# A change to a kernel

A Trainium2 kernel in raw Bass. Each change is traced through the code before it is run; then its result is given, and at the end why.

## The inputs

From the reference program:

~~~python
kernel_name = 'mk_seq_preln_d1_jaxref_r2_18dd4c'
_drawn_inputs = setup_inputs
def setup_inputs(seed: int=0):
    np.random.seed(seed)
    _w = jnp.asarray
    def _L0_attn_setup():
        import jax, jax.numpy as jnp
        import numpy as np
        N_HEADS = 16
        WINDOW = 128
        def _sliding_window_bias(seq_len: int) -> jnp.ndarray:
            i = jnp.arange(seq_len)[:, None]
            j = jnp.arange(seq_len)[None, :]
            allowed = jnp.abs(i - j) <= WINDOW
            return jnp.where(allowed, 0.0, -jnp.inf).astype(jnp.float32)
        key = jax.random.key(seed)
        ks = jax.random.split(key, 6)
        B, S, D = (2, 1024, 512)
        std = 0.02
        x = jax.random.normal(ks[0], (B, S, D), dtype=jnp.float32)
        wq = jax.random.normal(ks[1], (D, D), dtype=jnp.float32) * std
        wk = jax.random.normal(ks[2], (D, D), dtype=jnp.float32) * std
        wv = jax.random.normal(ks[3], (D, D), dtype=jnp.float32) * std
        wo = jax.random.normal(ks[4], (D, D), dtype=jnp.float32) * std
        bq = jnp.zeros((D,), jnp.float32)
        bk = jnp.zeros((D,), jnp.float32)
        bv = jnp.zeros((D,), jnp.float32)
        bo = jnp.zeros((D,), jnp.float32)
        return {'x': x, 'wq': wq, 'bq': bq, 'wk': wk, 'bk': bk, 'wv': wv, 'bv': bv, 'wo': wo, 'bo': bo}
    _L0_attn_in = _L0_attn_setup()
    def _L0_ffn_setup():
        import jax, jax.numpy as jnp
        import numpy as np
        IN_FEATURES = 512
        OUT_FEATURES = 512
        B, S = (8, 2048)
        key = jax.random.key(seed)
        kx, kw = jax.random.split(key)
        x = jax.random.normal(kx, (B, S, IN_FEATURES), dtype=jnp.float32)
        weight = jax.random.normal(kw, (OUT_FEATURES, IN_FEATURES), dtype=jnp.float32) * 0.1
        bias = jnp.zeros((OUT_FEATURES,), dtype=jnp.float32)
        return {'x': x, 'weight': weight, 'bias': bias}
    _L0_ffn_in = _L0_ffn_setup()
    _d = {'L0_attn_x': _L0_attn_in['x'], 'L0_attn_wq': _L0_attn_in['wq'], 'L0_attn_bq': _L0_attn_in['bq'], 'L0_attn_wk': _L0_attn_in['wk'], 'L0_attn_bk': _L0_attn_in['bk'], 'L0_attn_wv': _L0_attn_in['wv'], 'L0_attn_bv': _L0_attn_in['bv'], 'L0_attn_wo': _L0_attn_in['wo'], 'L0_attn_bo': _L0_attn_in['bo'], 'L0_ffn_weight': _L0_ffn_in['weight'], 'L0_ffn_bias': _L0_ffn_in['bias']}
    _x0 = _d['L0_attn_x']
    _d['L0_attn_x'] = jax.random.normal(jax.random.fold_in(jax.random.key(seed), 1), (4, 2048, 512), dtype=_x0.dtype)
    del _x0
    return _d
def setup_inputs(seed=0):
    import zlib
    import numpy as np
    out = dict(_drawn_inputs(seed))
    spreads = {'L0_attn_bq': (0.0, 0.8),
     'L0_attn_bk': (0.0, 0.8),
     'L0_attn_bv': (0.0, 0.1),
     'L0_attn_bo': (0.0, 0.1),
     'L0_ffn_bias': (0.0, 0.1)}
    factors = {'L0_attn_wq': 7.621, 'L0_attn_wk': 7.45, 'L0_attn_wv': 3.438}
    for name, (base, spread) in spreads.items():
        noise = np.random.default_rng([zlib.crc32(name.encode()), seed]).standard_normal(out[name].shape)
        drawn = base * np.exp(spread * noise) if base else spread * noise
        out[name] = jnp.asarray(drawn.astype(out[name].dtype))
    for name, factor in factors.items():
        out[name] = (out[name] * factor).astype(out[name].dtype)
    return out
~~~

## The kernel

This version passes the check below. Parts that the changes do not touch are left out, as marked.

~~~python
from contextlib import ExitStack
import concourse.bass as bass
from concourse import mybir
F32 = mybir.dt.float32
F32R = mybir.dt.float32r
BF16 = mybir.dt.bfloat16
ALU = mybir.AluOpType
ACT = mybir.ActivationFunctionType
AX_X = mybir.AxisListType.X
P = 128
BATCH, SEQ, D = 4, 2048, 512
HEADS = 16
DH = D // HEADS
SCALE = DH ** -0.5
EPS = 1e-5
KT = D // P
GROUPS = D // P
HG = P // DH
ROWS = BATCH * SEQ
BLOCKS = ROWS // P
CB = 4
CHUNKS = BLOCKS // CB
CHUNK = CB * P
SLOTS = CB * GROUPS
RING = 2 * CB
WIN = 3 * P
SEQ_CHUNKS = SEQ // CHUNK
PAIRS = 4
YR = 2 * PAIRS
AHEAD = 4
MASKED = -1e30
FAR = 3e38
ROUND = 1.5 * 2.0 ** 23
QMAX, QMIN = 127.0, -128.0
PLAN = {0: ["Q2"], 1: ["Q3"], 2: ["X0", "O"], 3: ["X1", "V0"], 4: ["X2", "V1"], 5: ["X3", "K0"], 6: ["O"],
        7: ["K1"], 8: ["K2"], 9: ["K3"], 10: ["O"], 11: ["V2"], 12: ["V3"], 13: ["Q0"], 14: ["O"], 15: ["Q1"]}
HEAD = ["wk", "wv", "X0", "X1", "X2", "X3", "wq", "K0", "K1", "K2", "K3", "Q0", "Q1", "wo", "V0", "V1", "V2", "V3"]
HEAD_START = [name for name in HEAD if name[0] != "w"]
WEIGHTS = [name[1] for name in HEAD if name[0] == "w"]
LAST_PLAN = {9: "W0", 11: "W1", 12: "W2", 13: "W3"}
def step_units(first, last):
    out = []
    for s in range(SLOTS):
        for u in PLAN[s]:
            kind, i = u[0], int(u[1:] or 0)
            if kind == "O" and first and s < GROUPS:
                continue
            if last and not (kind == "O" or (kind == "Q" and i >= 2)):
                continue
            out.append((s, kind, i))
        if last and s in LAST_PLAN:
            out.append((s, "W", int(LAST_PLAN[s][1:])))
    return out
FULL = step_units(False, False)
WITH_HI = "X"
HI_FULL = sum(k in WITH_HI for _, k, _ in FULL)
def preln_block_kernel(nc, x, wq, bq, wk, bk, wv, bv, wo, bo, wf, bf, out):
# ... lines 58 to 61 left out
    with ctx:
        def sb(name, shape, dt):
            return ctx.enter_context(nc.sbuf_tensor(name, shape, dt))
        def sem(name):
            return ctx.enter_context(nc.semaphore(name))
# ... lines 67 to 73 left out
        v = sb("v", [P, RING, D], F32)
        probs = sb("probs", [P, 2 * HG, WIN], F32)
        PT_W = HG * WIN + P
        probs_t = sb("probs_t", [P, 2, PT_W], F32)
        att = sb("att", [P, 2, GROUPS, P], F32)
        att_hi = sb("att_hi", [P, GROUPS, P], F32R)
        att_lo = sb("att_lo", [P, GROUPS, P], F32R)
# ... lines 81 to 88 left out
        ident_b = sb("ident_b", [P, P], BF16)
        mask = sb("mask", [P, WIN], BF16)
        neg_max = sb("neg_max", [P, 2 * HG], F32)
        row_sum = sb("row_sum", [P, 2 * HG], F32)
        inv_sum = sb("inv_sum", [P, 2, HG], F32)
        spread = sb("spread", [P, 2, HG, DH], F32)
        bn = sb("bn", [P, 2, 6], F32)
        bn_x1 = sb("bn_x1", [P, 2, 6], F32)
# ... lines 97 to 108 left out
        banks = [ctx.enter_context(nc.psum_tensor(f"bank{i}", [P, 512], F32)) for i in range(8)]
        scores = banks[0:4]
        t_bank = banks[4:6]
        o_bank = banks[6]
        pj = banks[7]
        head_bank = [banks[7], banks[6], banks[5], banks[4]]
# ... lines 115 to 137 left out
        out_even = sem("out_even")
        out_odd = sem("out_odd")
        pv_done = sem("pv_done")
        att_done = sem("att_done")
        att_high = sem("att_high")
        att_low = sem("att_low")
# ... lines 144 to 166 left out
        def count(value):
            return max(value, 0) if isinstance(value, int) else value
        def hold(eng):
            eng.sem_inc(held)
        UNIT0 = len(HEAD_START) - 1
        HI0 = sum(u[0] in WITH_HI for u in HEAD_START)
        def units(c, first, last):
            lst, hi = [], 0
            base = UNIT0 + c * len(FULL) + (1 if first else 0)
            for j, (s, kind, i) in enumerate(step_units(first, last)):
                lst.append((s, kind, i, base + j, HI0 + c * HI_FULL + hi))
                hi += kind in WITH_HI
            return lst
        def out_unit(c, first, last, s):
            return next(u for t, kind, _, u, _ in units(c, first, last) if t == s and kind == "O")
        def steps(eng, step):
            step(0, 0, True, False, 0)
            step(1, 1, False, False, 1)
            with eng.Fori(0, (CHUNKS - 4) // SEQ_CHUNKS) as t:
                for i in range(2, 2 + SEQ_CHUNKS):
                    step(t * SEQ_CHUNKS + i, i % 2, False, False, i % SEQ_CHUNKS)
            step(CHUNKS - 2, 0, False, False, SEQ_CHUNKS - 2)
            step(CHUNKS - 1, 1, False, True, SEQ_CHUNKS - 1)
        def seen(phase, s):
            q = s // GROUPS
            if s < 0:
                phase, q = (phase - 1) % SEQ_CHUNKS, CB - 1
            return (1 if phase == 0 and q == 0 else 0), (2 if phase == SEQ_CHUNKS - 1 and q == CB - 1 else 3)
        END = (0, 2)
        stage = [probs[:, :, :].rearrange("p a b -> p (a b)")[:, 0:KT * D].rearrange("p (t n) -> p t n", t=KT),
                 probs_t[:, :, :].rearrange("p a b -> p (a b)")[:, 0:KT * D].rearrange("p (t n) -> p t n", t=KT)]
        weights = {"q": wq, "k": wk, "v": wv, "o": wo}
        NW = len(weights)
# ... lines 200 to 202 left out
        y_in = [y_in_pair[i // 2][:, i % 2, :] for i in range(YR)]
        y_t = [probs_t[:, :, :].rearrange("p a b -> p (a b)")[:, i * D:(i + 1) * D] for i in range(4)]
        y_base_pair = [v[:, 2 * i:2 * i + 2, :] for i in range(PAIRS)]
        y_base = [v[:, i, :] for i in range(YR)]
        int_rows, int_cols = (att[:, i, :, :].rearrange("p g r -> p (g r)").bitcast(BF16).rearrange("p (i n) -> p i n", i=2)
                              for i in range(2))
        y_bank_t = [scores[i][:, 0:D // 2].bitcast(BF16) for i in range(2)]
        y_bank_m = [scores[2 + i] for i in range(2)]
        def previous_out(c, first, last, q):
            if q > 0:
                if first and q == 1:
                    return 0
                return out_unit(c, first, last, (q - 1) * GROUPS + 2) + 1
            if isinstance(c, int) and c == 0:
                return 0
            if isinstance(c, int) and c == CHUNKS:
                return out_unit(CHUNKS - 1, False, True, SLOTS - 2) + 1
            place = [j for j, (s, kind, _) in enumerate(FULL) if kind == "O"][-1]
            return UNIT0 + (c - 1) * len(FULL) + place + 1
        block = ctx.enter_context(nc.Block())
        @block.sync
        def _(sp):
            def load_x(c):
                sp.dma_start(x_in[:, :, :], x_blocks[:, bass.ds(c * CB, CB), :]).then_inc(x_loaded, 16)
            def load_res(b, parity):
                sp.dma_start(x_res[:, parity, :], x_blocks[:, bass.ds(b, 1), :]).then_inc(res_loaded[parity], 16)
# ... lines 229 to 242 left out
            def load_y(p, i):
                sp.dma_start(y_in_pair[i], out_blocks[:, bass.ds(p * 2, 2), :]).then_inc(y_loaded[i], 16)
            def store_x1(b, parity, done):
                sp.wait_ge(unit_free, done + 1)
                sp.dma_start(out_blocks[:, bass.ds(b, 1), :], x_res[:, parity, :]).then_inc(x1_stored[parity], 16)
            def step(c, half, first, last, phase):
                us = units(c, first, last)
                for s, kind, i, u, _ in us:
                    if kind == "X" and i == CB - 1:
                        sp.wait_ge(unit_done, u + 1)
                        if isinstance(c, int) and c + 2 >= CHUNKS:
                            sp.dma_start(wf_stage[:, :, :], wf.rearrange("(t p) n -> p t n", p=P)).then_inc(wf_loaded, 16)
                        else:
                            load_x(c + 2)
                    if kind == "W" and i == KT - 1:
                        sp.wait_ge(unit_done, u + 1)
                        load_y(0, 0)
                        load_y(1, 1)
                    if kind == "O":
                        q = s // GROUPS
                        parity = (q + 1) % 2
                        b = c * CB - 1 + q
                        store_x1(b, parity, u)
                        if not (first and q == 1):
                            sp.wait_ge(x1_stored[1 - parity], half_count(b, 1 - parity))
                        sp.wait_ge(x1_done, count(b))
                        load_res(b + 1, 1 - parity)
            def half_count(b, parity):
                if isinstance(b, int):
                    return 8 * (b + 1 if parity == 0 else b)
                return b * 8 + (8 if parity == 0 else 0)
            steps(sp, step)
            store_x1(BLOCKS - 1, 1, UNIT0 + (CHUNKS - 1) * len(FULL) + len(step_units(False, True)))
# ... lines 276 to 280 left out
            def store_y(p, i):
                sp.wait_ge(y_done, p * 2 + 2)
                sp.dma_start(out_blocks[:, bass.ds(p * 2, 2), :], y_base_pair[i]).then_inc(y_stored[i], 16)
# ... lines 284 to 296 left out
        def _(pool):
            n_const = 0
            def made(ins):
                nonlocal n_const
                n_const += 1
                ins.then_inc(consts, 1)
            def rstd(k):
                pool.wait_ge(stat_done, (k + 1) * CB)
                hold(pool)
                nc.gpsimd.tensor_scalar(ln_stat[:, :, 1], ln_stat[:, :, 1], EPS, None, ALU.add).then_inc(eps_done, 1)
                pool.wait_ge(eps_done, k + 1)
                nc.gpsimd.tensor_tensor(ln_rstd[:, :], ln_stat[:, :, 1], minus_half[:, :],
                                        ALU.pow).then_inc(rstd_done, 1)
# ... lines 310 to 322 left out
            made(nc.gpsimd.affine_select(out=mask[:, 0:P], in_=mask[:, 0:P], compare_op=ALU.is_ge, fill=MASKED,
                                         base=0, pattern=[[1, P]], channel_multiplier=-1))
            made(nc.gpsimd.affine_select(out=mask[:, 2 * P:WIN], in_=mask[:, 2 * P:WIN], compare_op=ALU.is_ge,
                                         fill=MASKED, base=0, pattern=[[-1, P]], channel_multiplier=1))
            pool.wait_ge(consts, n_const)
            made(nc.gpsimd.tensor_copy(ident_b[:, :], ident[:, :]))
            assert n_const == N_CONST
            def residual(b, parity):
                pool.wait_ge(res_loaded[parity], (b + 2 - parity) * 8 if isinstance(b, int) else b * 8 + (16 - 8 * parity))
                nc.gpsimd.tensor_tensor(x_res[:, parity, :], x_res[:, parity, :], bias_o[:, :],
                                        ALU.add).then_inc(res_ready, 1)
            rstd(1)
            pool.wait_ge(b_loaded, 5 * 16)
            def x1_power(k, lo, n):
                e = bass.ds(k * CB + lo, n)
                pool.wait_ge(stat_kept, k + 1)
                hold(pool)
                nc.gpsimd.tensor_tensor(peak[:, 0, e], stats[:, e, 1], epsilon[:, 0:n], ALU.add).then_inc(x1_var, 1)
                pool.wait_ge(x1_var, k + 1)
                nc.gpsimd.tensor_tensor(rstd1[:, e], peak[:, 0, e], minus_half[:, 0:n], ALU.pow).then_inc(x1_rstd, 1)
            def low(b, parity, u_before):
                pool.wait_ge(att_high, b + 1)
                pool.wait_ge(unit_done, u_before)
                nc.gpsimd.tensor_tensor(att_lo[:, :, :], att[:, parity, :, :], att_hi[:, :, :].bitcast(F32),
                                        ALU.subtract).then_inc(att_low, 1)
            def repeat(n, parity):
                pool.wait_ge(inv_done, n + 1)
                pool.wait_ge(turned, count((n - 1) * HG))
                hold(pool)
                nc.gpsimd.tensor_copy(spread[:, parity, :, :], inv_sum[:, parity, :].unsqueeze(2).to_broadcast([P, HG, DH])
                                      ).then_inc(spread_done, 1)
            def step(c, half, first, last, phase):
                us = units(c, first, last)
                for s in range(SLOTS):
                    q = s // GROUPS
                    if s == 12 and not (isinstance(c, int) and c + 2 >= CHUNKS):
                        rstd(c + 2)
                    if not (first and s == 0):
                        repeat(c * SLOTS + s - 1, (s - 1) % 2)
                    if s % GROUPS == 1 and not (first and q == 0):
                        b = c * CB - 1 + q
                        low(b, (q + 1) % 2, previous_out(c, first, last, q))
                    if s % GROUPS == 0:
                        if not (first and q == 0):
                            residual(c * CB - 1 + q, (q + 1) % 2)
                    if s == 3 and not first:
                        x1_power(c - 1, *((1, CB - 1) if isinstance(c, int) and c == 1 else (0, CB)))
                    if last and s == 7:
                        pool.wait_ge(w_sums, 1)
                        nc.gpsimd.partition_all_reduce(small[:, 1:2], small[:, 0:1], P,
                                                       bass.bass_isa.ReduceOp.add).then_inc(w_sums, 1)
# ... lines 374 to 378 left out
            def biased(i, t):
                pool.wait_ge(y_loaded[i], t * 16 + 16)
                if not isinstance(t, int):
                    pool.wait_ge(y_stored[i], t * 16)
                nc.gpsimd.tensor_tensor(y_base_pair[i], y_in_pair[i], bias_f[:, :].unsqueeze(1).to_broadcast([P, 2, D]),
                                        ALU.add).then_inc(y_biased, 1)
            pool.wait_ge(pv_done, BLOCKS * GROUPS)
            biased(0, 0)
            x1_power(CHUNKS, 0, 1)
# ... lines 388 to 395 left out
        def _(act):
            def high(kind, i, u, hi_no, half, pj=pj):
                act.wait_ge(unit_done, u + 1)
                if kind == "X":
                    nc.scalar.copy(xt_hi[:, :, i * P:(i + 1) * P],
                                   pj[:, :].rearrange("p (t r) -> p t r", t=KT)).then_inc(unit_high, 1)
                else:
                    to, bias = ((queries_t[:, i, :], bias_q) if kind == "Q" else
                                (keys_t[:, i, half * CHUNK:(half + 1) * CHUNK], bias_k))
                    nc.scalar.activation(to, pj[:, :], ACT.Identity, bias=bias[:, i:i + 1]).then_inc(unit_free, 1)
            r = u = hi = 0
            for name in HEAD:
                if name[0] == "w":
                    for t in range(KT):
                        act.wait_ge(w_turned, r + 1)
                        nc.scalar.copy(w_hi[name[1]][:, t, :], scores[r % 4][:, :]).then_inc(w_high, 1)
                        r += 1
                    continue
                if name[0] in WITH_HI:
                    high(name[0], int(name[1:]), u, hi, 0, head_bank[u % 4])
                    hi += 1
                u += 1
            act.wait_ge(consts, N_CONST)
            act.wait_ge(b_loaded, 5 * 16)
            def copy_even(n, parity, h, keys):
                act.wait_ge(turned, n * HG + h + 1)
                if h == 0:
                    act.wait_ge(pv_done, count(n - 1))
                nc.scalar.copy(probs_t[:, parity, h * WIN + keys[0] * P:h * WIN + keys[1] * P],
                               t_bank[0][:, keys[0] * P:keys[1] * P]).then_inc(out_even, 1)
            def slot(n, parity, has_previous, early, keys, keys_before):
                if has_previous:
                    copy_even(n - 1, 1 - parity, 0, keys_before)
                for kind, i, u, hi_no in early:
                    high(kind, i, u, hi_no, None)
                if has_previous:
                    copy_even(n - 1, 1 - parity, 2, keys_before)
                for h in range(HG):
                    j = parity * HG + h
                    act.wait_ge(max_done, n * HG + h + 1)
                    cols = slice(keys[0] * P, keys[1] * P)
                    nc.scalar.activation(probs[:, j, cols], probs[:, j, cols], ACT.Exp, bias=neg_max[:, j:j + 1], scale=-1.0,
                                         accum_out=row_sum[:, j:j + 1]).then_inc(exp_done, 1)
            def att_split(b, parity, u_before):
                act.wait_ge(att_done, (b + 1) * GROUPS)
                act.wait_ge(unit_done, u_before)
                act.wait_ge(att_low, b)
                nc.scalar.copy(att_hi[:, :, :], att[:, parity, :, :]).then_inc(att_high, 1)
            def step(c, half, first, last, phase):
                us = units(c, first, last)
                for s in range(SLOTS):
                    early = [(kind, i, u, hi_no) for t, kind, i, u, hi_no in us if t == s and kind == "X"]
                    slot(c * SLOTS + s, s % 2, not (first and s == 0), early, seen(phase, s), seen(phase, s - 1))
                    q = s // GROUPS
                    if s % GROUPS == 1 and not (first and q == 0):
                        att_split(c * CB - 1 + q, (q + 1) % 2, previous_out(c, first, last, q))
                    for t, kind, i, u, hi_no in us:
                        if t == s and kind in "KQ":
                            high(kind, i, u, hi_no, 1 - half)
            steps(act, step)
            last_slot = BLOCKS * GROUPS - 1
            copy_even(last_slot, last_slot % 2, 0, END)
            copy_even(last_slot, last_slot % 2, 2, END)
            att_split(BLOCKS - 1, 1, previous_out(CHUNKS, False, True, 0))
            def integer(b, i4):
                act.wait_ge(y_round, b + 1)
                act.wait_ge(y_turned, count(b - 1))
                nc.scalar.activation(int_rows[:, i4 % 2, :], y_t[i4], ACT.Relu, bias=unround[:, :]).then_inc(y_int, 1)
            def copy_ints(b, i):
                act.wait_ge(y_turned, b + 1)
                act.wait_ge(y_mm, count(b - 1))
                nc.scalar.activation(int_cols[:, i, :], y_bank_t[i], ACT.Identity, bias=unshift[:, :]).then_inc(y_copied, 1)
            integer(0, 0)
            integer(1, 1)
            copy_ints(0, 0)
            integer(2, 2)
            copy_ints(1, 1)
            integer(3, 3)
            with act.Fori(0, BLOCKS // 4 - 1) as t:
                for i in range(4):
                    copy_ints(t * 4 + i + 2, i % 2)
# ... lines 477 to 480 left out
        def _(dve):
            def block_stats(i, k):
                nc.vector.bn_stats(bn[:, i % 2, :], x_in[:, i, :]).then_inc(bn_done, 1)
                dve.wait_ge(bn_done, k * CB + i + 1)
                hold(dve)
                nc.vector.bn_aggr(ln_stat[:, i, :], bn[:, i % 2, :]).then_inc(stat_done, 1)
            def norm(i, k):
                nc.vector.tensor_scalar(x_in[:, i, :], x_in[:, i, :], ln_stat[:, i, 0:1], ln_rstd[:, i:i + 1],
                                        ALU.subtract, ALU.mult).then_inc(normed, 1)
            dve.wait_ge(x_loaded, 16)
            for i in range(CB):
                block_stats(i, 0)
            def finish(kind, i, u, hi, half, chunk, pj=pj):
                if kind == "X":
                    dve.wait_ge(unit_high, hi + 1)
                    cols = xt_lo[:, :, i * P:(i + 1) * P]
                    nc.vector.tensor_tensor(cols, pj[:, :].rearrange("p (t r) -> p t r", t=KT),
                                            xt_hi[:, :, i * P:(i + 1) * P].bitcast(F32), ALU.subtract).then_inc(unit_free, 1)
                elif kind in "QK":
                    dve.wait_ge(unit_done, u + 1)
                    to, bias = ((queries_t[:, i, :], bias_q) if kind == "Q" else
                                (keys_t[:, i, half * CHUNK:(half + 1) * CHUNK], bias_k))
                    nc.vector.tensor_scalar(to, pj[:, :], bias[:, i:i + 1], None, ALU.add).then_inc(unit_free, 1)
                elif kind == "V":
                    dve.wait_ge(unit_done, u + 1)
                    nc.vector.tensor_tensor(v[:, half * CB + i, :], pj[:, :], bias_v[:, :], ALU.add).then_inc(unit_free, 1)
                elif kind == "W":
                    dve.wait_ge(unit_done, u + 1)
                    nc.vector.tensor_scalar(ternary[:, i, :], pj[:, :], small[:, 3:4], None, ALU.is_lt).then_inc(w_below, 1)
                    dve.wait_ge(w_below, i + 1)
                    nc.vector.scalar_tensor_tensor(out=ternary[:, i, :], in0=pj[:, :], scalar=small[:, 2:3],
                                                   in1=ternary[:, i, :], op0=ALU.is_gt,
                                                   op1=ALU.subtract).then_inc(unit_free, 1)
            def weight_sums():
                dve.wait_ge(wf_loaded, 16)
                nc.vector.tensor_reduce(small[:, 0:1], wf_stage[:, :, :].rearrange("p t n -> p (t n)"), AX_X, ALU.add,
                                        apply_absolute_value=True).then_inc(w_sums, 1)
            def weight_scale():
                dve.wait_ge(w_sums, 2)
                nc.vector.tensor_scalar(small[:, 1:2], small[:, 1:2], 1.0 / (D * D), None, ALU.mult).then_inc(w_scale, 1)
                dve.wait_ge(w_scale, 1)
                nc.vector.tensor_scalar(small[:, 2:3], small[:, 1:2], 0.5, None, ALU.mult).then_inc(w_scale, 1)
                nc.vector.tensor_scalar(small[:, 3:4], small[:, 1:2], -0.5, None, ALU.mult).then_inc(w_scale, 1)
                dve.wait_ge(w_scale, 3)
            def finish_out(q, half, b, u):
                parity = (q + 1) % 2
                stat = x1_stat[:, half, q, :]
                dve.wait_ge(unit_done, u + 1)
                dve.wait_ge(res_ready, b + 1)
                hold(dve)
                nc.vector.tensor_tensor_reduce(out=x_res[:, parity, :], in0=pj[:, :], in1=x_res[:, parity, :], scale=1.0,
                                               scalar=-FAR, op0=ALU.add, op1=ALU.max,
                                               accum_out=stat[:, 2:3]).then_inc(unit_free, 1)
            def x1_stats(q, half, b, u):
                parity = (q + 1) % 2
                stat = x1_stat[:, half, q, :]
                dve.wait_ge(unit_free, u + 1)
                nc.vector.bn_stats(bn_x1[:, parity, :], x_res[:, parity, :]).then_inc(x1_bn, 1)
                nc.vector.tensor_reduce(stat[:, 3:4], x_res[:, parity, :], AX_X, ALU.min).then_inc(x1_bn, 1)
                dve.wait_ge(x1_bn, 2 * b + 1 if isinstance(b, int) else b * 2 + 1)
                hold(dve)
                nc.vector.bn_aggr(stat[:, 0:2], bn_x1[:, parity, :]).then_inc(x1_done, 1)
# ... lines 543 to 557 left out
                    dve.wait_ge(consts, N_CONST)
                finish(name[0], int(name[1:]), u, hi, 0, 0, head_bank[u % 4])
                hi += name[0] in WITH_HI
                u += 1
                if name == "K2":
                    dve.wait_ge(x_loaded, 2 * 16)
                    for i in range(CB):
                        block_stats(i, 1)
            dve.wait_ge(rstd_done, 2)
            for i in range(CB):
                norm(i, 1)
            def copy_odd(n, parity, h, keys):
                dve.wait_ge(turned, n * HG + h + 1)
                if h == 1:
                    dve.wait_ge(pv_done, count(n - 1))
                lo, hi = keys[0] * P, keys[1] * P
                if h == HG - 1:
                    hi = WIN + P
                nc.vector.tensor_copy(probs_t[:, parity, h * WIN + lo:h * WIN + hi], t_bank[1][:, lo:hi]).then_inc(out_odd, 1)
            def invert(n, parity):
                dve.wait_ge(exp_done, (n + 1) * HG)
                nc.vector.reciprocal(inv_sum[:, parity, :],
                                     row_sum[:, parity * HG:(parity + 1) * HG]).then_inc(inv_done, 1)
            def maximum(n, parity, h, keys):
                j = parity * HG + h
                dve.wait_ge(qk_done, n * HG + h + 1)
                dve.wait_ge(turned, count((n - 2) * HG + h + 1))
                hold(dve)
                cols = slice(keys[0] * P, keys[1] * P)
                nc.vector.tensor_tensor_reduce(out=probs[:, j, cols], in0=scores[h][:, cols], in1=mask[:, cols], scale=-SCALE,
                                               scalar=FAR, op0=ALU.add, op1=ALU.min,
                                               accum_out=neg_max[:, j:j + 1]).then_inc(max_done, 1)
            def normalise(n, parity, g, block_parity):
                dve.wait_ge(pv_done, n + 1)
                dve.wait_ge(out_odd, (n + 1) * 2)
                nc.vector.tensor_tensor(att[:, block_parity, g, :], o_bank[:, g * P:(g + 1) * P],
                                        probs_t[:, parity, HG * WIN:PT_W], ALU.mult).then_inc(att_done, 1)
            def step(c, half, first, last, phase):
                us = units(c, first, last)
                for s in range(SLOTS):
                    n, parity, q = c * SLOTS + s, s % 2, s // GROUPS
                    has_previous = not (first and s == 0)
                    keys, keys_before = seen(phase, s), seen(phase, s - 1)
                    if has_previous:
                        invert(n - 1, 1 - parity)
                        copy_odd(n - 1, 1 - parity, 1, keys_before)
                    for t, kind, i, u, hi_no in us:
                        if t == s and kind == "X":
                            finish(kind, i, u, hi_no, 1 - half, c + 1)
                    maximum(n, parity, 0, keys)
                    maximum(n, parity, 1, keys)
                    if has_previous:
                        copy_odd(n - 1, 1 - parity, 3, keys_before)
                    maximum(n, parity, 2, keys)
                    maximum(n, parity, 3, keys)
                    for t, kind, i, u, _ in us:
                        if t == s - 1 and kind == "O":
                            x1_stats(t // GROUPS, half, c * CB - 1 + t // GROUPS, u)
                    no_more = isinstance(c, int) and c + 2 >= CHUNKS
                    if 8 <= s < 12 and not no_more:
                        if s == 8:
                            dve.wait_ge(x_loaded, 16 * 3 + 16 * c if isinstance(c, int) else c * 16 + 48)
                        block_stats(s - 8, c + 2)
                    if s >= 12 and not no_more:
                        if s == 12:
                            dve.wait_ge(rstd_done, c + 3)
                        norm(s - 12, c + 2)
                    if last and s == 6:
                        weight_sums()
                    if last and s == 8:
                        weight_scale()
                    for t, kind, i, u, hi_no in us:
                        if t == s and kind == "O":
                            finish_out(q, half, c * CB - 1 + q, u)
                        elif t == s and kind in "VW":
                            finish(kind, i, u, hi_no, 1 - half, c + 1)
                    if has_previous:
                        normalise(n - 1, 1 - parity, (s - 1) % GROUPS, ((s - 1) // GROUPS) % 2)
                dve.wait_ge(x1_done, c * CB + CB - 1)
                lo = 1 if first else 0
                nc.vector.tensor_copy(stats[:, bass.ds(c * CB + lo, CB - lo), :],
                                      x1_stat[:, half, lo:CB, :]).then_inc(stat_kept, 1)
            steps(dve, step)
            last_slot = BLOCKS * GROUPS - 1
            copy_odd(last_slot, 1, 1, END)
            invert(last_slot, 1)
            copy_odd(last_slot, 1, 3, END)
            normalise(last_slot, 1, GROUPS - 1, 1)
            last_unit = UNIT0 + (CHUNKS - 1) * len(FULL) + len(step_units(False, True))
            finish_out(0, 0, BLOCKS - 1, last_unit)
            x1_stats(0, 0, BLOCKS - 1, last_unit)
            dve.wait_ge(x1_done, BLOCKS)
            nc.vector.tensor_copy(stats[:, BLOCKS, :], x1_stat[:, 0, 0, :]).then_inc(stat_kept, 1)
            dve.wait_ge(stat_kept, CHUNKS + 1)
            dve.wait_ge(x1_rstd, CHUNKS + 1)
            nc.vector.tensor_tensor(peak[:, 0, 1:], stats[:, 1:, 2], stats[:, 1:, 0], ALU.subtract).then_inc(tail, 1)
            nc.vector.tensor_tensor(peak[:, 1, 1:], stats[:, 1:, 0], stats[:, 1:, 3], ALU.subtract).then_inc(tail, 1)
            dve.wait_ge(tail, 2)
            nc.vector.tensor_tensor(peak[:, 0, 1:], peak[:, 0, 1:], peak[:, 1, 1:], ALU.max).then_inc(tail, 1)
            dve.wait_ge(tail, 3)
            nc.vector.tensor_tensor(peak[:, 1, 1:], peak[:, 0, 1:], rstd1[:, 1:], ALU.mult).then_inc(tail, 1)
            dve.wait_ge(tail, 4)
            nc.vector.tensor_reduce(small[:, 4:5], peak[:, 1, 1:], AX_X, ALU.max).then_inc(tail, 1)
            dve.wait_ge(tail_pool, 1)
            nc.vector.tensor_scalar(small[:, 6:7], small[:, 5:6], 1.0 / QMAX, None, ALU.mult).then_inc(tail, 1)
            dve.wait_ge(tail, 6)
            nc.vector.reciprocal(small[:, 7:8], small[:, 6:7]).then_inc(tail, 1)
            nc.vector.tensor_tensor(small[:, 8:9], small[:, 1:2], small[:, 6:7], ALU.mult).then_inc(tail, 1)
            dve.wait_ge(tail, 8)
            nc.vector.tensor_scalar(q_scale[:, 1:], rstd1[:, 1:], small[:, 7:8], None, ALU.mult).then_inc(tail, 1)
            dve.wait_ge(tail, 9)
            def shift(b, i, t):
                dve.wait_ge(y_loaded[i // 2], (t + 1) * 16)
                dve.wait_ge(y_int, count(b - 3))
                nc.vector.tensor_scalar(y_t[i % 4], y_in[i], stats[:, bass.ds(b + 1, 1), 0], q_scale[:, bass.ds(b + 1, 1)],
                                        ALU.subtract, ALU.mult).then_inc(y_shift, 1)
            def round_up(b, i):
                dve.wait_ge(y_shift, b + 1)
                nc.vector.tensor_scalar(y_t[i % 4], y_t[i % 4], ROUND, ROUND + QMAX, ALU.add, ALU.min).then_inc(y_round, 1)
            def result(b, pair, i):
                dve.wait_ge(y_mm, b + 1)
                dve.wait_ge(y_biased, pair + 1)
                nc.vector.scalar_tensor_tensor(out=y_base[i], in0=y_bank_m[i % 2][:, :], scalar=small[:, 8:9],
                                               in1=y_base[i], op0=ALU.mult, op1=ALU.add).then_inc(y_done, 1)
            shift(0, 0, 0)
            round_up(0, 0)
# ... lines 684 to 700 left out
        def _(pe):
            pe.wait_ge(consts, N_IDENT)
            def turn_weight(first_r):
                for r in range(first_r, first_r + KT):
                    i, t = r // KT, r % KT
                    if t == 0:
                        pe.wait_ge(w_loaded[i % 2], 16 * (i // 2 + 1))
                    pe.wait_ge(w_split, count(r - 3))
                    for o in range(KT):
                        last = nc.tensor.transpose(scores[r % 4][:, o * P:(o + 1) * P],
                                                   stage[i % 2][:, o, t * P:(t + 1) * P], ident[:, :])
                    last.then_inc(w_turned, 1)
            def product(dst, stat_hi, stat_lo, mov_hi, mov_lo):
                for t in range(KT):
                    nc.tensor.matmul(dst, stat_hi(t), mov_hi(t), start=(t == 0), stop=False)
                    nc.tensor.matmul(dst, stat_hi(t), mov_lo(t), start=False, stop=False)
                    last = nc.tensor.matmul(dst, stat_lo(t), mov_hi(t), start=False, stop=(t == KT - 1))
                return last
            def unit(kind, i, u, b, chunk, pj=pj, freed=None):
                pe.wait_ge(unit_free, u if freed is None else freed)
                if kind == "X":
                    pe.wait_ge(normed, chunk * CB + i + 1)
                    for t in range(KT):
                        last = nc.tensor.transpose(pj[:, t * P:(t + 1) * P], x_in[:, i, t * P:(t + 1) * P], ident[:, :])
                elif kind in "QK":
                    hi, lo = w_hi[kind.lower()], w_lo[kind.lower()]
                    cols = slice(i * P, (i + 1) * P)
                    last = product(pj[:, :], lambda t: hi[:, t, cols], lambda t: lo[:, t, cols],
                                   lambda t: xt_hi[:, t, :], lambda t: xt_lo[:, t, :])
                elif kind == "V":
                    cols = slice(i * P, (i + 1) * P)
                    last = product(pj[:, :], lambda t: xt_hi[:, t, cols], lambda t: xt_lo[:, t, cols],
                                   lambda t: w_hi["v"][:, t, :], lambda t: w_lo["v"][:, t, :])
                elif kind == "O":
                    pe.wait_ge(att_low, b + 1)
                    last = product(pj[:, :], lambda t: att_hi[:, t, :], lambda t: att_lo[:, t, :],
                                   lambda t: w_hi["o"][:, t, :], lambda t: w_lo["o"][:, t, :])
                elif kind == "W":
                    pe.wait_ge(wf_loaded, 16)
                    for o in range(KT):
                        last = nc.tensor.transpose(pj[:, o * P:(o + 1) * P], wf_stage[:, o, i * P:(i + 1) * P], ident[:, :])
                last.then_inc(unit_done, 1)
            r = u = 0
            for name in HEAD:
# ... lines 745 to 748 left out
                if name[1:] == "0" and name[0] != "X":
                    pe.wait_ge(w_split, KT * (WEIGHTS.index(name[0].lower()) + 1))
                unit(name[0], int(name[1:]), u, None, 0, head_bank[u % 4],
                     count(u - 3) if name[0] == "X" else max(u - 3, CB))
                u += 1
            pe.wait_ge(unit_free, len(HEAD_START))
            def window(q, half, keys):
                slots = [(j, (half * CB + q + j - 1) % RING) for j in range(*keys)]
                pieces = []
                for j, k in slots:
                    if pieces and pieces[-1][1] == k * P:
                        pieces[-1] = (pieces[-1][0], (k + 1) * P, pieces[-1][2])
                    else:
                        pieces.append((k * P, (k + 1) * P, j * P))
                return slots, pieces
            def score(n, c, q, g, half, phase, keys):
                _, pieces = window(q, half, keys)
                rows_q = slice(q * P, (q + 1) * P)
                for h in range(HG):
                    pe.wait_ge(max_done, count((n - 1) * HG + h + 1))
                    part = slice(h * DH, (h + 1) * DH)
                    for j, (lo, hi, at) in enumerate(pieces):
                        last = nc.tensor.matmul(scores[h][:, at:at + hi - lo], queries_t[part, g, rows_q],
                                                keys_t[part, g, lo:hi], start=(j == 0), stop=(j == len(pieces) - 1),
                                                tile_position=(part.start, 0), skip_group_check=True)
                    last.then_inc(qk_done, 1)
            def turn(n, parity, h, keys):
                pe.wait_ge(exp_done, n * HG + h + 1)
                if h % 2 == 0:
                    pe.wait_ge(out_even, n * 2 + h // 2)
                else:
                    pe.wait_ge(out_odd, n * 2 + h // 2)
                for j in range(*keys):
                    last = nc.tensor.transpose(t_bank[h % 2][:, j * P:(j + 1) * P],
                                               probs[:, parity * HG + h, j * P:(j + 1) * P], ident[:, :])
                if h == HG - 1:
                    pe.wait_ge(spread_done, n + 1)
                    last = nc.tensor.transpose(t_bank[1][:, WIN:WIN + P],
                                               spread[:, parity, :, :].rearrange("p h d -> p (h d)"), ident[:, :])
                last.then_inc(turned, 1)
            def attend(n, parity, q, g, half, keys):
                slots, _ = window(q, half, keys)
                pe.wait_ge(out_even, (n + 1) * 2)
                pe.wait_ge(out_odd, (n + 1) * 2)
                pe.wait_ge(att_done, n)
                for j, k in slots:
                    for h in range(HG):
                        col = g * P + h * DH
                        last = nc.tensor.matmul(o_bank[h * DH:(h + 1) * DH, g * P:(g + 1) * P], v[:, k, col:col + DH],
                                                probs_t[:, parity, h * WIN + j * P:h * WIN + (j + 1) * P],
                                                start=(j == keys[0]), stop=(j == keys[1] - 1), tile_position=(0, h * DH),
                                                skip_group_check=True)
                last.then_inc(pv_done, 1)
            def step(c, half, first, last_step, phase):
                us = units(c, first, last_step)
                for s in range(SLOTS):
                    n, parity, q, g = c * SLOTS + s, s % 2, s // GROUPS, s % GROUPS
                    has_previous = not (first and s == 0)
                    if s > 0:
                        q1, g1, half1 = (s - 1) // GROUPS, (s - 1) % GROUPS, half
                    else:
                        q1, g1, half1 = CB - 1, GROUPS - 1, 1 - half
                    keys, keys_before = seen(phase, s), seen(phase, s - 1)
                    if has_previous:
                        turn(n - 1, 1 - parity, 0, keys_before)
                        turn(n - 1, 1 - parity, 1, keys_before)
                    for t, kind, i, u, _ in us:
                        if t == s and kind == "X":
                            unit(kind, i, u, None, c + 1)
                    score(n, c, q, g, half, phase, keys)
                    if has_previous:
                        turn(n - 1, 1 - parity, 2, keys_before)
                        turn(n - 1, 1 - parity, 3, keys_before)
                    for t, kind, i, u, _ in us:
                        if t == s and kind != "X":
                            unit(kind, i, u, c * CB - 1 + q, c + 1)
                    if has_previous:
                        attend(n - 1, 1 - parity, q1, g1, half1, keys_before)
            steps(pe, step)
            last_slot = BLOCKS * GROUPS - 1
            for h in range(HG):
                turn(last_slot, 1, h, END)
            attend(last_slot, 1, CB - 1, GROUPS - 1, 1, END)
            unit("O", 0, UNIT0 + (CHUNKS - 1) * len(FULL) + len(step_units(False, True)), BLOCKS - 1, None)
            def turn_ints(b, j):
                pe.wait_ge(y_int, b + 1)
                pe.wait_ge(y_copied, count(b - 1))
                for t in range(KT):
                    last = nc.tensor.transpose(y_bank_t[j][:, t * P:(t + 1) * P], int_rows[:, j, t * P:(t + 1) * P],
                                               ident_b[:, :])
                last.then_inc(y_turned, 1)
            def multiply(b, j):
                pe.wait_ge(y_copied, b + 1)
                pe.wait_ge(y_done, count(b - 1))
                for t in range(KT):
                    last = nc.tensor.matmul(y_bank_m[j][:, :], int_cols[:, j, t * P:(t + 1) * P], ternary[:, t, :],
                                            start=(t == 0), stop=(t == KT - 1))
                last.then_inc(y_mm, 1)
            for b in range(2):
                turn_ints(b, b)
            multiply(0, 0)
            turn_ints(2, 0)
            multiply(1, 1)
            with pe.Fori(1, BLOCKS // 2 - 1) as t:
                turn_ints(t * 2 + 1, 1)
                multiply(t * 2, 0)
                turn_ints(t * 2 + 2, 0)
                multiply(t * 2 + 1, 1)
            turn_ints(BLOCKS - 1, 1)
            multiply(BLOCKS - 2, 0)
            multiply(BLOCKS - 1, 1)
N_CONST = 10
N_IDENT = 2
_INS = ["L0_attn_x", "L0_attn_wq", "L0_attn_bq", "L0_attn_wk", "L0_attn_bk", "L0_attn_wv", "L0_attn_bv",
        "L0_attn_wo", "L0_attn_bo", "L0_ffn_weight", "L0_ffn_bias"]
_OUT = ((BATCH, SEQ, D), "float32")
def kernel(**inputs):
# ... lines 866 to 871 left out
    for name in _INS:
        a = _np.ascontiguousarray(inputs[name])
        arrays[f"in_{name}_dram"] = a
        args.append(nc.dram_tensor(f"in_{name}_dram", a.shape, _mybir.dt.from_np(a.dtype), kind="ExternalInput").ap())
    shape, dtype = _OUT
    args.append(nc.dram_tensor("out_0_dram", shape, _mybir.dt.from_np(_np.dtype(dtype)), kind="ExternalOutput").ap())
# ... lines 878 to 881 left out
~~~

## The check

Each version is built for the chip and then run in the instruction-level simulator with its race detector on. The run must end, and the outputs must be finite and agree with the reference within bounds. A version can fail by a data race, a semaphore race, a deadlock, NaN or inf, wrong values, a read of memory that it has not written, or a refusal by the build. The simulator fills memory that was never written with NaN and refuses most reads of bytes that still belong to an earlier tile.

## Change 1, to the kernel above

~~~diff
--- before.py
+++ after.py
@@ -631,8 +631,9 @@
                             finish_out(q, half, c * CB - 1 + q, u)
                         elif t == s and kind in "VW":
                             finish(kind, i, u, hi_no, 1 - half, c + 1)
-                    if has_previous:
-                        normalise(n - 1, 1 - parity, (s - 1) % GROUPS, ((s - 1) // GROUPS) % 2)
+                    if has_previous and parity == 0:
+                        normalise(n - 2, 0, (s - 2) % GROUPS, ((s - 2) // GROUPS) % 2)
+                        normalise(n - 1, 1, (s - 1) % GROUPS, ((s - 1) // GROUPS) % 2)
                 dve.wait_ge(x1_done, c * CB + CB - 1)
                 lo = 1 if first else 0
                 nc.vector.tensor_copy(stats[:, bass.ds(c * CB + lo, CB - lo), :],
@@ -642,6 +643,7 @@
             copy_odd(last_slot, 1, 1, END)
             invert(last_slot, 1)
             copy_odd(last_slot, 1, 3, END)
+            normalise(last_slot - 1, 0, GROUPS - 2, 1)
             normalise(last_slot, 1, GROUPS - 1, 1)
             last_unit = UNIT0 + (CHUNKS - 1) * len(FULL) + len(step_units(False, True))
             finish_out(0, 0, BLOCKS - 1, last_unit)
@@ -790,7 +792,8 @@
                 slots, _ = window(q, half, keys)
                 pe.wait_ge(out_even, (n + 1) * 2)
                 pe.wait_ge(out_odd, (n + 1) * 2)
-                pe.wait_ge(att_done, n)
+                if parity == 0:
+                    pe.wait_ge(att_done, n)
                 for j, k in slots:
                     for h in range(HG):
                         col = g * P + h * DH
@@ -804,10 +807,7 @@
                 for s in range(SLOTS):
                     n, parity, q, g = c * SLOTS + s, s % 2, s // GROUPS, s % GROUPS
                     has_previous = not (first and s == 0)
-                    if s > 0:
-                        q1, g1, half1 = (s - 1) // GROUPS, (s - 1) % GROUPS, half
-                    else:
-                        q1, g1, half1 = CB - 1, GROUPS - 1, 1 - half
+                    q2, half2 = ((s - 2) // GROUPS, half) if s > 0 else (CB - 1, 1 - half)
                     keys, keys_before = seen(phase, s), seen(phase, s - 1)
                     if has_previous:
                         turn(n - 1, 1 - parity, 0, keys_before)
@@ -822,12 +822,14 @@
                     for t, kind, i, u, _ in us:
                         if t == s and kind != "X":
                             unit(kind, i, u, c * CB - 1 + q, c + 1)
-                    if has_previous:
-                        attend(n - 1, 1 - parity, q1, g1, half1, keys_before)
+                    if has_previous and parity == 0:
+                        attend(n - 2, 0, q2, (s - 2) % GROUPS, half2, keys_before)
+                        attend(n - 1, 1, q2, (s - 1) % GROUPS, half2, keys_before)
             steps(pe, step)
             last_slot = BLOCKS * GROUPS - 1
             for h in range(HG):
                 turn(last_slot, 1, h, END)
+            attend(last_slot - 1, 0, CB - 1, GROUPS - 2, 1, END)
             attend(last_slot, 1, CB - 1, GROUPS - 1, 1, END)
             unit("O", 0, UNIT0 + (CHUNKS - 1) * len(FULL) + len(step_units(False, True)), BLOCKS - 1, None)
             def turn_ints(b, j):
~~~

### Trace

1. Hunks, in order.
 - DVE `step`: `normalise` runs only when `parity == 0`, for slots n-2 and n-1. It touches `o_bank`, `probs_t[:, 0/1, HG*WIN:PT_W]`, `att`, `pv_done`, `out_odd`, `att_done`.
 - DVE tail: adds `normalise(last_slot - 1, 0, GROUPS - 2, 1)`.
 - PE `attend`: `pe.wait_ge(att_done, n)` only for parity 0.
 - PE `step`: `q1, g1, half1` become `q2, half2`.
 - PE `step`: `attend` runs in pairs at even s.
 - PE tail: adds `attend(last_slot - 1, 0, CB - 1, GROUPS - 2, 1, END)`.

2. Indices. Is each pair given the right block and group?
 - c=0, s=2: `attend(0, 0, 0, 0, half)` and `attend(1, 1, 0, 1, half)`. DVE takes g 0 and 1, block parity 0.
 - s=4: slots 2 and 3, q2 = 0, g 2 and 3.
 - s=0 of c=1: q2 = CB-1, half2 = 1-half, (-2)%4 = 2 and (-1)%4 = 3. On DVE (-2)//4 = -1 and -1%2 = 1, which is q=3's parity.
 - `keys_before` is `seen(phase, s-1)`. For even s, s-1 and s-2 have the same q, and for s=0 the `s < 0` branch gives CB-1 to both.
 - Tail: 64*4 = 256 slots, last_slot 255. Slot 254 (s=14) handles 252 and 253, s=15 handles none, and the tail handles 254 (g 2) and 255 (g 3).
 Every slot is handled once, in ascending order, so the counts of `pv_done` and `att_done` keep their meaning.

3. Can the later attends starve a copy? `copy_even(m)` and `copy_odd(m, h=1)` wait for `pv_done >= m-1`, and both run in slot m+1.
 - Slot 4, m=3: needs 2, and attends 0 and 1 ran in slot 2.
 - Slot 5, m=4: needs 3, and attends 2 and 3 ran at the end of slot 4.
 - Tail, m=255: needs 254, and slot 254 gave 254.
 Each need is met by work earlier in PE's queue than the turns that follow. For the pair at slot n, `out_even` and `out_odd` must reach 2(n-1) and then 2n. `copy_odd(n-1, 3)` and `copy_even(n-1, 2)` stand in slot n before the DVE's normalises and need only turns that PE issues before `attend`. No cycle.

4. Can `att_split` starve? In slot s=4q+1 it waits for `att_done >= (b+1)*GROUPS`, with b = 4c-1+q, so 16c+4q. The last such normalise is slot 16c+4q-1, which DVE runs in slot 16c+4q, an even slot, as its n-1. The unit "O" at s=4q+2 therefore has its input as before. The tail's `att_split(63)` waits for 256, given by the two tail normalises. No deadlock here.

5. Is `probs_t` reused too early?
 - The probability columns of parity 0 are overwritten by copies of slot n, which wait for `pv_done >= n-1`, so after `attend(n-2)`.
 - The spread columns of parity 0 are read by `normalise(n-2)` in slot n and overwritten by `copy_odd(n, 3)` in slot n+1. Both are on VectorE, whose queue the Trainium skill calls strict FIFO. The writer follows the reader there, and several other DVE instructions stand between them.
 - Parity 1 is overwritten one slot later still.
 That access closes on a chain of waits: `copy_odd(n, 3)` waits for `turned`, which PE's `turn(n, 3)` raises only after waiting for `out_odd >= 2n+1`, and that count comes from `copy_odd(n, 1)`, which follows `normalise(n-2)` on VectorE.

6. Is `att` rewritten under a reader? A block's first normalise is now one slot later than it was, on the buffer whose `att_split` and `low` served block b-2, six or more slots earlier. The move widens that distance.
 `v`: V3 at s=12 replaces the previous chunk's block 3, last needed by attends 16c to 16c+3, which finish in slot 16c+4. PE issues those before the V3 unit, and the DVE writer waits for that unit's `unit_done`.

7. Now `o_bank`. It is `banks[6]`, one tensor `[P, 512]` of F32: 512*4 = 2048 bytes, exactly one PSUM bank. `attend` writes `o_bank[h * DH:(h + 1) * DH, g * P:(g + 1) * P]` for h = 0..3, all four quadrants. `normalise` reads `o_bank[:, g * P:(g + 1) * P]`, all four quadrants too. Different g means different columns of the same bank.
 The old order: `attend(n)` waited for `att_done >= n`, so slot n-1 had been read out before PE wrote again, and `normalise(n)` waited for `pv_done >= n+1`. PE and DVE alternated on the bank.

8. The new order, traced at n=2, slot 2:
 - PE: `attend(0)` waits out_even 2, out_odd 2, att_done 0. It writes columns 0:128 and its last matmul raises `pv_done` to 1.
 - PE: `attend(1)` has parity 1, so it waits only for out_even 4 and out_odd 4. It writes columns 128:256.
 - DVE: `normalise(0, 0, 0, 0)` waits `pv_done >= 1` and `out_odd >= 2`, then reads columns 0:128.
 - DVE: `normalise(1, ...)` waits `pv_done >= 2`.
 Does anything hold `normalise(0)` until `attend(1)` ends? Its `dve.wait_ge(pv_done, n + 1)` has n=0, so 1 is enough, and that is reached before `attend(1)` starts. Does anything hold `attend(1)` until `normalise(0)` ends? The `att_done` wait is gone for parity 1. `out_odd >= 4` is met by `copy_odd(1, 3)`, which precedes `normalise(0)` on DVE and says nothing about it. `out_even` comes from ACT's copies, which do not wait for this read either.
 So the PE write and the DVE read of one bank, in the same quadrants, are unordered.

9. Does column disjointness save it? The Trainium skill's PSUM page says that two engines on the same bank and quadrant at once collide even at disjoint columns, that the hardware does not arbitrate, and that colliding reads return wrong data. Its rule is to guard by bank and quadrant, not by address. The removed wait was that guard. With DVE already waiting at `pv_done`, the read begins just as the following matmuls issue.

10. Middle trip, c=5, s=6: n=86. `normalise(84)` needs `pv_done >= 85`, while `attend(85)` goes on after `attend(84)` with no `att_done` wait: the same pair, g=0 against g=1. At s=8 it is g=2 against g=3. Tail: `normalise(254)` needs 255 while `attend(255)` writes. Across pairs, `attend(86)` waits `att_done >= 86`, so that boundary is ordered.
 Accumulation: each `start` clears bits in its own quadrant after the earlier group has completed, so no sum is lost through the flags.

11. Weighing: index, count and liveness checks hold, and no shape or operand is new. The one fault is in every pair from slot 2 on: PE's odd `attend` against DVE's even `normalise` in `banks[6]`. No semaphore orders them in either direction, so the race detector is forecast to report a PSUM bank conflict before any output is compared. The remaining doubt is whether the detector judges by bank or by address.

Verdict before the run: it fails with a data race (chance of passing: 14 in 100).

### Result

The version failed with a data race.

~~~text
PsumBankConflict: PSUM bank conflict (core 0): PE WRITE(bank6) and the earlier DVE READ(bank6) both use PSUM bank 6, partitions 0-31, and nothing orders them: the earlier instruction is DVE instruction #86 and engine PE is only synchronized with DVE instructions through #81.
Prior Instruction I-5230 : DVE TensorTensor wait:S[out_odd]>=2 out=[dt.float32@att_set:[[1024, 128], [1, 128]]] in=[dt.float32@bank6_set:[[512, 128], [1, 128]], dt.float32@probs_t_set+1536:[[3328, 128], [1, 128]]] op=AluOpType.mult  update:S[att_done]++1
Current Instruction I-10988 :  PE Matmult wait:S[out_odd]>=4 out=[dt.float32@bank6_set+128:[[512, 32], [1, 128]]] in=[dt.float32@probs_t_set+1792:[[3328, 128], [1, 128]], dt.float32@v_set+128:[[4096, 128], [1, 32]]] start_tensor_calc=True stop_tensor_calc=False tile_size=(128, 32) tile_position=(0, 0) 
~~~

## Trying a fix

Steps 7 to 9 found this: DVE #86, waiting out_odd>=2, is `normalise(0)` reading bank6; PE's write at +128, waiting out_odd>=4, is `attend(1)`, and PE knows DVE only through #81. The repair makes even `normalise` wait for the odd attend; restoring `att_done` would deadlock the pairing on nothing useful.

~~~diff
--- before.py
+++ after.py
@@ -589,5 +589,5 @@
                                                accum_out=neg_max[:, j:j + 1]).then_inc(max_done, 1)
             def normalise(n, parity, g, block_parity):
-                dve.wait_ge(pv_done, n + 1)
+                dve.wait_ge(pv_done, n + (2 - parity))
                 dve.wait_ge(out_odd, (n + 1) * 2)
                 nc.vector.tensor_tensor(att[:, block_parity, g, :], o_bank[:, g * P:(g + 1) * P],
~~~

For an even slot n the wait becomes n+2, so both attends end before DVE reads bank 6; the next pair already waits for both reads through `att_done`. The odd count stays n+1. The new wait could starve only if the odd attend needed a later DVE instruction, but its copies stand before the normalises in the steps and the tail. The remaining risk is a second fault hidden behind the first, which the trace's buffer checks make small. Chance of passing: 92 in 100.

The patched version passed the check.

The pass confirms that the longer wait orders each even read after its pair's odd attend; the patched version was not run on a chip. It cures the fault and keeps the pairing, giving up only the overlap that the bank forbids. "would deadlock the pairing" is false: `attend(1)` would need `att_done` 1 from `normalise(0)`, which then needs only `attend(0)`. That mend, untried, would restore the old alternation within the pair.

## Why change 1 failed

TensorE and VectorE may use one bank and quadrant only one at a time, even at disjoint columns. The Trainium skill's PSUM page states this, and the check enforces it. Before the change, `pe.wait_ge(att_done, n)` on every attend, with `dve.wait_ge(pv_done, n + 1)` on every normalise, kept the two engines alternating on the bank. That page measured wrong reads and error 1004 when such accesses overlap, so a chip would be exposed too; not run.

The trace in hindsight. Step 8 decided it, by showing that `out_odd >= 4` orders nothing between `attend(1)` and `normalise(0)`. Step 9 supplied the bank rule. The doubt left in step 11, bank or address, is settled: the conflict was reported for columns starting at 0 and at 128.

Step 6 is false in "six or more slots earlier". `att_split` of block b-2 stands at s = 4(q-1)+1 = 4q-3, and the first normalise of block b at s = 4q+2, which is five slots. The conclusion that the move widens the distance stands: it was four before.

The counts in steps 2, 4 and 10 recompute correctly: 256 slots, `att_done` 16c+4q, `pv_done` 85 at n=86. The patch keeps the pair order and raises the wait of `normalise(84)` from 85 to 86.

To carry over. When a change drops a wait between two engines' accesses to PSUM because their columns differ, check whether they share a bank and quadrant. If they do, each such pair of accesses needs an order in one direction: here either the read waits for every write of the batch, not only the first, or the later writes wait for the read.
